# LSTM recurrence rework: input products and bias seeded into the gate PSUM banks through a selection matmul, shorter Vector and Scalar chains per step, and a bias table replicated over partitions

A Trainium2 kernel in raw Bass, reviewed for correctness before it was run.

## The reference

~~~python
import numpy as np
import jax
import jax.numpy as jnp
def _softmax(x, axis=-1):
    return jax.nn.softmax(x, axis=axis)
def _gelu(x):
    return jax.nn.gelu(x, approximate=True)
def _silu(x):
    return jax.nn.silu(x)
def _sigmoid(x):
    return jax.nn.sigmoid(x)
def _layernorm(x, axis=-1, eps=1e-05):
    m = jnp.mean(x, axis=axis, keepdims=True)
    v = jnp.var(x, axis=axis, keepdims=True)
    return (x - m) / jnp.sqrt(v + eps)
def _scatter_add(tgt, idx, src, axis=0):
    return tgt.at[idx].add(src)
def _segment_sum(src, seg, n):
    return jax.ops.segment_sum(src, seg, n)
kernel_name = 'mk_cond_resid_d4_seqx_r2_9fddeb'
def setup_inputs(seed: int=0):
    np.random.seed(seed)
    _w = jnp.asarray
    def _rec_inputs():
        import jax
        import jax.numpy as jnp
        _rk = jax.random.key(seed)
        x = -0.000125 + 0.9999 * jax.random.normal(jax.random.fold_in(_rk, 1), (4, 1024, 512), jnp.float32)
        _lenS = 1024 - jax.random.randint(jax.random.fold_in(_rk, 7), (4,), 0, max(1, 1024 // 4) + 1, jnp.int32)
        _lenS2 = 1024 - jax.random.randint(jax.random.fold_in(_rk, 8), (4,), 0, max(1, 1024 // 4) + 1, jnp.int32)
        cond_1024 = jax.random.uniform(jax.random.fold_in(_rk, 11), (4, 512), jnp.float32, 0.0, 0.999927)
        return (x, cond_1024)
    x, cond_1024 = _rec_inputs()
    def _L0_cond_setup():
        import jax, jax.numpy as jnp
        import numpy as np
        TEMPERATURE = 2.0
        key = jax.random.key(seed)
        k1, k2 = jax.random.split(key)
        B, N, D = (16, 1024, 512)
        x = jax.random.normal(k1, (B, N, D), dtype=jnp.float32)
        random_values = jax.random.uniform(k2, (B, D), dtype=jnp.float32)
        return {'x': x, 'random_values': random_values}
    _L0_cond_all = _L0_cond_setup()
    _L0_cond_in = {k: v for k, v in _L0_cond_all.items() if k in ()}
    del _L0_cond_all
    def _L1_cond_setup():
        import jax, jax.numpy as jnp
        import numpy as np
        N, T, D, H = (64, 256, 512, 512)
        def lstm_scan(x, h0, Wx, Wh, b):
            xW = jnp.einsum('ntd,dg->ntg', x, Wx) + b
            Hdim = h0.shape[1]
            c0 = jnp.zeros_like(h0)
            def step(carry, xw_t):
                prev_h, prev_c = carry
                a = xw_t + prev_h @ Wh
                i = jax.nn.sigmoid(a[:, :Hdim])
                f = jax.nn.sigmoid(a[:, Hdim:2 * Hdim])
                o = jax.nn.sigmoid(a[:, 2 * Hdim:3 * Hdim])
                g = jnp.tanh(a[:, 3 * Hdim:])
                next_c = f * prev_c + i * g
                next_h = o * jnp.tanh(next_c)
                return ((next_h, next_c), next_h)
            _, hs = jax.lax.scan(step, (h0, c0), jnp.swapaxes(xW, 0, 1))
            return jnp.swapaxes(hs, 0, 1)
        key = jax.random.key(seed)
        k1, k2, k3, k4 = jax.random.split(key, 4)
        x = jax.random.normal(k1, (N, T, D), dtype=jnp.float32)
        h0 = jax.random.normal(k2, (N, H), dtype=jnp.float32)
        Wx = jax.random.normal(k3, (D, 4 * H), dtype=jnp.float32) / np.sqrt(D)
        Wh = jax.random.normal(k4, (H, 4 * H), dtype=jnp.float32) / np.sqrt(H)
        b = jnp.zeros((4 * H,), dtype=jnp.float32)
        return {'x': x, 'h0': h0, 'Wx': Wx, 'Wh': Wh, 'b': b}
    _L1_cond_all = _L1_cond_setup()
    _L1_cond_in = {k: v for k, v in _L1_cond_all.items() if k in ('Wx', 'Wh', 'b')}
    del _L1_cond_all
    def _L2_cond_setup():
        import jax, jax.numpy as jnp
        import numpy as np
        EPS = 1e-08
        key = jax.random.key(seed)
        ks = jax.random.split(key, 8)
        B, S, D, H = (8, 1024, 512, 512)
        scale = 1.0 / np.sqrt(D)
        return {'input_seq': jax.random.normal(ks[0], (B, S, D), dtype=jnp.float32), 'initial_hidden': jax.random.normal(ks[1], (B, H), dtype=jnp.float32), 'W_f': jax.random.normal(ks[2], (H, D), dtype=jnp.float32) * scale, 'b_f': jnp.zeros((H,), dtype=jnp.float32), 'W_i': jax.random.normal(ks[3], (H, D), dtype=jnp.float32) * scale, 'b_i': jnp.zeros((H,), dtype=jnp.float32), 'W_h': jax.random.normal(ks[4], (H, D), dtype=jnp.float32) * scale, 'b_h': jnp.zeros((H,), dtype=jnp.float32)}
    _L2_cond_all = _L2_cond_setup()
    _L2_cond_in = {k: v for k, v in _L2_cond_all.items() if k in ('W_f', 'b_f', 'W_i', 'b_i', 'W_h', 'b_h')}
    del _L2_cond_all
    def _L3_cond_setup():
        import jax, jax.numpy as jnp
        import numpy as np
        N, T, D, H = (64, 256, 512, 512)
        key = jax.random.key(seed)
        k1, k2, k3, k4 = jax.random.split(key, 4)
        x = jax.random.normal(k1, (N, T, D), dtype=jnp.float32)
        h0 = jax.random.normal(k2, (N, H), dtype=jnp.float32)
        Wx = jax.random.normal(k3, (D, 4 * H), dtype=jnp.float32) / np.sqrt(D)
        Wh = jax.random.normal(k4, (H, 4 * H), dtype=jnp.float32) / np.sqrt(H)
        b = jnp.zeros((4 * H,), dtype=jnp.float32)
        return {'x': x, 'h0': h0, 'Wx': Wx, 'Wh': Wh, 'b': b}
    _L3_cond_all = _L3_cond_setup()
    _L3_cond_in = {k: v for k, v in _L3_cond_all.items() if k in ('Wx', 'Wh', 'b')}
    del _L3_cond_all
    return {'x': x, 'cond_1024': cond_1024, 'L1_cond_Wx': _L1_cond_in['Wx'], 'L1_cond_Wh': _L1_cond_in['Wh'], 'L1_cond_b': _L1_cond_in['b'], 'L2_cond_W_f': _L2_cond_in['W_f'], 'L2_cond_b_f': _L2_cond_in['b_f'], 'L2_cond_W_i': _L2_cond_in['W_i'], 'L2_cond_b_i': _L2_cond_in['b_i'], 'L2_cond_W_h': _L2_cond_in['W_h'], 'L2_cond_b_h': _L2_cond_in['b_h'], 'L3_cond_Wx': _L3_cond_in['Wx'], 'L3_cond_Wh': _L3_cond_in['Wh'], 'L3_cond_b': _L3_cond_in['b']}
def reference(x, cond_1024, L1_cond_Wx, L1_cond_Wh, L1_cond_b, L2_cond_W_f, L2_cond_b_f, L2_cond_W_i, L2_cond_b_i, L2_cond_W_h, L2_cond_b_h, L3_cond_Wx, L3_cond_Wh, L3_cond_b):
    import jax
    import jax.numpy as jnp
    def _L0_cond_ref(x, random_values):
        import jax, jax.numpy as jnp
        import numpy as np
        TEMPERATURE = 2.0
        ax = jnp.abs(x)
        p = ax / jnp.sum(ax, axis=1, keepdims=True)
        pi = jnp.exp(p * TEMPERATURE)
        thresholds = pi / jnp.sum(pi, axis=1, keepdims=True)
        cum = jnp.cumsum(thresholds, axis=1) + 0.001
        rv = random_values[:, None, :]
        chosen_idx = jnp.sum(cum <= rv, axis=1, keepdims=True)
        gathered = jnp.take_along_axis(ax, chosen_idx, axis=1)
        mask = ax >= gathered
        return x * mask
    def _L1_cond_ref(x, h0, Wx, Wh, b):
        import jax, jax.numpy as jnp
        import numpy as np
        N, T, D, H = (64, 256, 512, 512)
        def lstm_scan(x, h0, Wx, Wh, b):
            xW = jnp.einsum('ntd,dg->ntg', x, Wx) + b
            Hdim = h0.shape[1]
            c0 = jnp.zeros_like(h0)
            def step(carry, xw_t):
                prev_h, prev_c = carry
                a = xw_t + prev_h @ Wh
                i = jax.nn.sigmoid(a[:, :Hdim])
                f = jax.nn.sigmoid(a[:, Hdim:2 * Hdim])
                o = jax.nn.sigmoid(a[:, 2 * Hdim:3 * Hdim])
                g = jnp.tanh(a[:, 3 * Hdim:])
                next_c = f * prev_c + i * g
                next_h = o * jnp.tanh(next_c)
                return ((next_h, next_c), next_h)
            _, hs = jax.lax.scan(step, (h0, c0), jnp.swapaxes(xW, 0, 1))
            return jnp.swapaxes(hs, 0, 1)
        return lstm_scan(x, h0, Wx, Wh, b)
    def _L2_cond_ref(input_seq, initial_hidden, W_f, b_f, W_i, b_i, W_h, b_h):
        import jax, jax.numpy as jnp
        import numpy as np
        EPS = 1e-08
        forget_gate = jax.nn.sigmoid(jnp.einsum('bsd,hd->bsh', input_seq, W_f) + b_f)
        input_gate = jax.nn.sigmoid(jnp.einsum('bsd,hd->bsh', input_seq, W_i) + b_i)
        gate_sum = forget_gate + input_gate + EPS
        forget_norm = forget_gate / gate_sum
        input_norm = input_gate / gate_sum
        candidate = jnp.einsum('bsd,hd->bsh', input_seq, W_h) + b_h
        new_info = input_norm * candidate
        log_ret = jnp.log(forget_norm + EPS)
        log_cumprod = jnp.cumsum(log_ret, axis=1)
        B, _, H = log_cumprod.shape
        padded = jnp.concatenate([jnp.zeros((B, 1, H), dtype=log_cumprod.dtype), log_cumprod], axis=1)
        scaling = jnp.exp(log_cumprod[:, -1:, :] - padded[:, :-1, :])
        hidden = jnp.cumsum(scaling * new_info, axis=1)
        hidden = hidden + jnp.exp(log_cumprod) * initial_hidden[:, None, :]
        return hidden
    def _L3_cond_ref(x, h0, Wx, Wh, b):
        import jax, jax.numpy as jnp
        import numpy as np
        N, T, D, H = (64, 256, 512, 512)
        Hdim = h0.shape[1]
        xW = jnp.einsum('ntd,dg->ntg', x, Wx) + b
        c0 = jnp.zeros_like(h0)
        def step(carry, xw_t):
            prev_h, prev_c = carry
            A = xw_t + prev_h @ Wh
            i = jax.nn.sigmoid(A[:, 0:Hdim])
            f = jax.nn.sigmoid(A[:, Hdim:2 * Hdim])
            o = jax.nn.sigmoid(A[:, 2 * Hdim:3 * Hdim])
            g = jnp.tanh(A[:, 3 * Hdim:4 * Hdim])
            next_c = f * prev_c + i * g
            next_h = o * jnp.tanh(next_c)
            return ((next_h, next_c), next_h)
        _, hs = jax.lax.scan(step, (h0, c0), jnp.swapaxes(xW, 0, 1))
        return jnp.swapaxes(hs, 0, 1)
    x = x + _L0_cond_ref(x, cond_1024)
    x = x + _L1_cond_ref(x, cond_1024, L1_cond_Wx, L1_cond_Wh, L1_cond_b)
    x = x + _L2_cond_ref(x, cond_1024, L2_cond_W_f, L2_cond_b_f, L2_cond_W_i, L2_cond_b_i, L2_cond_W_h, L2_cond_b_h)
    x = x + _L3_cond_ref(x, cond_1024, L3_cond_Wx, L3_cond_Wh, L3_cond_b)
    return x
_drawn_inputs = setup_inputs
def setup_inputs(seed=0):
    import zlib
    import numpy as np
    out = dict(_drawn_inputs(seed))
    spreads = {'L1_cond_b': (0.0, 0.529),
     'L2_cond_b_f': (0.0, 0.8),
     'L2_cond_b_i': (0.0, 0.8),
     'L2_cond_b_h': (0.0, 0.8),
     'L3_cond_b': (0.0, 0.557)}
    factors = {'L2_cond_W_f': 8.0, 'L2_cond_W_i': 8.0, 'L2_cond_W_h': 6.547}
    for name, (base, spread) in spreads.items():
        noise = np.random.default_rng([zlib.crc32(name.encode()), seed]).standard_normal(out[name].shape)
        drawn = base * np.exp(spread * noise) if base else spread * noise
        out[name] = jnp.asarray(drawn.astype(out[name].dtype))
    for name, factor in factors.items():
        out[name] = (out[name] * factor).astype(out[name].dtype)
    return out
~~~

## The kernel before

This version passed the check below.

~~~python
import concourse.bass as bass
from concourse import mybir
from contextlib import ExitStack
F32 = mybir.dt.float32
F16 = mybir.dt.float16
I32 = mybir.dt.int32
ALU = mybir.AluOpType
ACT = mybir.ActivationFunctionType
AX = mybir.AxisListType
B, T, D = 4, 1024, 512
P = 128
NC = D // P
Q = 32
NJ = P // Q
G4 = 4 * D
NG = 4 * NC
TB = T // P
U = 8
UB = U * B
ROUNDS = T // U
XCOLS = T * B
XPAD = XCOLS + UB
H_SCALE = 2.0 ** 12
W_TOP = 2.0 ** 14
BIG = 3.0e38
class Sems:
    def __init__(self, nc, ctx, prefix, names):
        self.h = {n: ctx.enter_context(nc.semaphore(prefix + n)) for n in names.split()}
    def __getitem__(self, n):
        return self.h[n]
def load_and_sparsify(nc, m, x, cond, biases1):
    with ExitStack() as ctx:
        s = Sems(nc, ctx, "a_", "x0 x1 x2 x3 cond small id0 tp cpv cps one absd recs recl expd thd zs cum le edge "
                                "hot gat gate2 msk upd recp")
        tp = [ctx.enter_context(nc.psum_tensor(f"tp{i}", [P, 512], F32)) for i in range(4)]
        xin = m.xb_all[:, 0:B * TB * D].rearrange("p (n d) -> p n d", d=D)
        w = [m.scratch[:, i * T:(i + 1) * T] for i in range(14)]
        ax, pi, th, cu = w[0:2], w[2:4], w[4], w[5]
        mk = m.scratch[:, 6 * T:6 * T + T + 1]
        dd, gj, gm = w[8], w[9], w[10:12]
        ones = w[12]
        sm = m.small
        n_tiles = B * NC
        block = ctx.enter_context(nc.Block())
        def col(k, n):
            return sm[:, k * n_tiles + n:k * n_tiles + n + 1]
        def xt(n):
            b, c = divmod(n, NC)
            return m.xa[:, c, 0:XCOLS].rearrange("p (t b) -> p b t", b=B)[:, b, :]
        @block.sync
        def _(sp):
            for b in range(B):
                sp.dma_start(xin[:, b * TB:(b + 1) * TB, :],
                             x[b].rearrange("(n p) d -> p n d", p=P)).then_inc(s[f"x{b}"], 16)
            with nc.allow_non_contiguous_dma(reason="small vectors, features to partitions"):
                for c in range(NC):
                    sp.dma_start(m.cond[:, c, :], cond[:, c * P:(c + 1) * P].rearrange("b p -> p b")).then_inc(s["cond"], 16)
                for dst, src in biases1:
                    sp.dma_start(dst, src).then_inc(s["small"], 16)
            sp.wait_ge(s["small"], 16 * len(biases1))
        @block.gpsimd
        def _(pool):
            nc.gpsimd.memset(m.ident[:], 0.0).then_inc(s["id0"], 1)
            pool.wait_ge(s["id0"], 1)
            nc.gpsimd.affine_select(out=m.ident[:], in_=m.ident[:], compare_op=ALU.not_equal, fill=1.0,
                                    base=0, pattern=[[-1, P]], channel_multiplier=1).then_inc(s["id0"], 1)
            nc.gpsimd.memset(m.eps[:], 1e-8)
            nc.gpsimd.memset(m.xa[:, :, XCOLS:XPAD], 0.0).then_inc(s["one"], 1)
            for n in range(n_tiles):
                pool.wait_ge(s["msk"], n + 1)
                nc.gpsimd.tensor_tensor(xt(n), xt(n), gm[n % 2], ALU.mult).then_inc(s["upd"], 1)
        @block.tensor
        def _(pe):
            pe.wait_ge(s["id0"], 2)
            for n in range(B * TB):
                if n % TB == 0:
                    pe.wait_ge(s[f"x{n // TB}"], 16)
                if n >= 4:
                    pe.wait_ge(s["cpv"] if n % 2 == 0 else s["cps"], (n - 4) // 2 + 1)
                for c in range(NC):
                    last = nc.tensor.transpose(tp[n % 4][:, c * P:(c + 1) * P], xin[:, n, c * P:(c + 1) * P], m.ident[:])
                last.then_inc(s["tp"], 1)
        def out_of(n):
            b, tb = divmod(n, TB)
            dst = m.xa[:, :, 0:XCOLS].rearrange("p c (t b) -> p c b t", b=B)[:, :, b, tb * P:(tb + 1) * P]
            return dst, tp[n % 4][:].rearrange("p (c t) -> p c t", c=NC)
        @block.scalar
        def _(act):
            def absolute(n):
                if n % NC == 0:
                    act.wait_ge(s["cpv"], (n // NC + 1) * TB // 2)
                    act.wait_ge(s["cps"], (n // NC + 1) * TB // 2)
                if n >= 2:
                    act.wait_ge(s["msk"], n - 1)
                nc.scalar.activation(ax[n % 2], xt(n), ACT.Abs, accum_out=col(0, n)).then_inc(s["absd"], 1)
            def exponential(n):
                act.wait_ge(s["recs"], n + 1)
                if n >= 2:
                    act.wait_ge(s["thd"], n - 1)
                nc.scalar.activation(pi[n % 2], ax[n % 2], ACT.Exp, scale=col(2, n), accum_out=col(3, n)).then_inc(s["expd"], 1)
            for b in range(B):
                for n in range(b * TB + 1, (b + 1) * TB, 2):
                    act.wait_ge(s["tp"], n + 1)
                    dst, src = out_of(n)
                    nc.scalar.activation(dst, src, ACT.Copy).then_inc(s["cps"], 1)
                for n in range(b * NC, (b + 1) * NC):
                    absolute(n)
                    if n >= 1:
                        exponential(n - 1)
            exponential(n_tiles - 1)
        @block.vector
        def _(dve):
            nc.vector.memset(ones, 1.0).then_inc(s["zs"], 1)
            nc.vector.memset(mk[:, 0:1], 1.0).then_inc(s["zs"], 1)
            dve.wait_ge(s["zs"], 2)
            dve.wait_ge(s["cond"], 16 * NC)
            def reciprocal(n):
                dve.wait_ge(s["absd"], n + 1)
                nc.vector.reciprocal(col(1, n), col(0, n)).then_inc(s["recl"], 1)
                dve.wait_ge(s["recl"], n + 1)
                nc.vector.tensor_scalar(col(2, n), col(1, n), 2.0, None, ALU.mult).then_inc(s["recs"], 1)
            def tile(n):
                b, c = divmod(n, NC)
                rv = m.cond[:, c, b:b + 1]
                dve.wait_ge(s["expd"], n + 1)
                nc.vector.reciprocal(col(4, n), col(3, n)).then_inc(s["recp"], 1)
                dve.wait_ge(s["recp"], n + 1)
                nc.vector.tensor_scalar(th, pi[n % 2], col(4, n), None, ALU.mult).then_inc(s["thd"], 1)
                dve.wait_ge(s["thd"], n + 1)
                nc.vector.tensor_tensor_scan(cu, ones, th, 0.0, ALU.mult, ALU.add).then_inc(s["cum"], 1)
                dve.wait_ge(s["cum"], n + 1)
                nc.vector.tensor_scalar(mk[:, 1:T + 1], cu, 0.001, rv, ALU.add, ALU.is_le).then_inc(s["le"], 1)
                dve.wait_ge(s["le"], n + 1)
                nc.vector.tensor_tensor(dd, mk[:, 0:T], mk[:, 1:T + 1], ALU.subtract).then_inc(s["hot"], 1)
                dve.wait_ge(s["hot"], n + 1)
                nc.vector.tensor_tensor_reduce(out=gj, in0=dd, in1=ax[n % 2], scale=1.0, scalar=0.0, op0=ALU.mult,
                                               op1=ALU.add, accum_out=col(5, n)).then_inc(s["gat"], 1)
                dve.wait_ge(s["gat"], n + 1)
                nc.vector.scalar_tensor_tensor(col(6, n), mk[:, T:T + 1], BIG, col(5, n), ALU.mult, ALU.add).then_inc(s["gate2"], 1)
                dve.wait_ge(s["gate2"], n + 1)
                if n >= 2:
                    dve.wait_ge(s["upd"], n - 1)
                nc.vector.tensor_scalar(gm[n % 2], ax[n % 2], col(6, n), 1.0, ALU.is_ge, ALU.add).then_inc(s["msk"], 1)
            for b in range(B):
                for n in range(b * TB, (b + 1) * TB, 2):
                    dve.wait_ge(s["tp"], n + 1)
                    dst, src = out_of(n)
                    nc.vector.tensor_copy(dst, src).then_inc(s["cpv"], 1)
                for n in range(b * NC, (b + 1) * NC):
                    reciprocal(n)
                    if n >= 1:
                        tile(n - 1)
            tile(n_tiles - 1)
def lstm(nc, m, tag, xt, wx_sb, w16, wx, wh, bias, rounds=ROUNDS, also_load=()):
    with ExitStack() as ctx:
        s = Sems(nc, ctx, tag, "wh wx ready amax amaxall e2 e2c rcp sc hi lo h0 init xc xw xwt h gif o trg tro s1 pre s1o preo "
                               "next g ifd os fc ig c tc hh hhi xadd zero")
        sbt = lambda n, shape, dt=F32: ctx.enter_context(nc.sbuf_tensor(tag + n, shape, dt))
        pst = lambda n: ctx.enter_context(nc.psum_tensor(tag + n, [P, 512], F32))
        H = sbt("H", [P, 2, NC, 2 * B], F16)
        HH = sbt("HH", [P, U, NC * B])
        XC = sbt("XC", [P, NC, UB])
        XW = sbt("XW", [P, NG, UB])
        GT = sbt("GT", [P, 3 * NC, Q])
        OT = sbt("OT", [P, NC, Q])
        T1 = sbt("T1", [P, 3 * NC, B])
        T1O = sbt("T1O", [P, NC, B])
        PRE = sbt("PRE", [P, 3, NC * B])
        PREO = sbt("PREO", [P, NC * B])
        SG = sbt("SG", [P, NC * B])
        SIF = sbt("SIF", [P, 2, NC * B])
        SO = sbt("SO", [P, NC * B])
        FC = sbt("FC", [P, NC * B])
        IG = sbt("IG", [P, NC * B])
        C = sbt("C", [P, NC * B])
        TC = sbt("TC", [P, NC * B])
        amax, amaxall, e2, rcp, sc, inv = (sbt(n, [P, 1]) for n in ("amax", "amaxall", "e2", "rcp", "sc", "inv"))
        PG, PO, PX = pst("PG"), pst("PO"), pst("PX")
        stage = m.scratch[:, 0:NC * G4].rearrange("p (k n) -> p k n", k=NC)
        block = ctx.enter_context(nc.Block())
        tile_cols = lambda w, k, j, lo, hi: w[:, k, :].rearrange("p (gc j i) -> p gc j i", j=NJ, i=Q)[:, lo:hi, j, :]
        by_unit = lambda a: a.rearrange("p (c b) -> p c b", b=B)
        def gates_first(dst, src, sp, sem):
            v = src.rearrange("(k p) n -> p k n", p=P)
            sp.dma_start(dst[:, :, 0:D], v[:, :, 3 * D:]).then_inc(sem, 16)
            sp.dma_start(dst[:, :, D:], v[:, :, 0:3 * D]).then_inc(sem, 16)
        @block.sync
        def _(sp):
            gates_first(stage, wh, sp, s["wh"])
            gates_first(wx_sb, wx, sp, s["wx"])
            for dst, src in also_load:
                sp.dma_start(dst, src).then_inc(s["next"], 16)
            if also_load:
                sp.wait_ge(s["next"], 16 * len(also_load))
        @block.gpsimd
        def _(pool):
            nc.gpsimd.memset(HH[:], 0.0).then_inc(s["xadd"], 1)
            nc.gpsimd.tensor_copy(XC[:], xt[:, :, 0:UB]).then_inc(s["xc"], 1)
            pool.wait_ge(s["amax"], 1)
            nc.gpsimd.partition_all_reduce(amaxall[:], amax[:], P, bass.bass_isa.ReduceOp.max).then_inc(s["amaxall"], 1)
            with pool.Fori(0, rounds) as r:
                pool.wait_ge(s["xw"], r + 1)
                nc.gpsimd.tensor_copy(XC[:], xt[:, :, bass.ds((r + 1) * UB, UB)]).then_inc(s["xc"], 1)
                pool.wait_ge(s["h"], r * U + (U + 1))
                for c in range(NC):
                    here = xt[:, c, bass.ds(r * UB, UB)].rearrange("p (u b) -> p u b", b=B)
                    last = nc.gpsimd.tensor_tensor(here, here, HH[:].rearrange("p u (c b) -> p u c b", b=B)[:, :, c, :], ALU.add)
                last.then_inc(s["xadd"], 1)
        @block.tensor
        def _(pe):
            def x_product(n):
                k, half = divmod(n, 2)
                lo, hi = half * (NG // 2), (half + 1) * (NG // 2)
                for j in range(NJ):
                    last = nc.tensor.matmul(PX[Q * j:Q * j + UB, lo * Q:hi * Q], XC[:, k, :], tile_cols(wx_sb, k, j, lo, hi),
                                            start=(n == 0), stop=(n == U - 1), skip_group_check=True)
                return last
            pe.wait_ge(s["wx"], 32)
            pe.wait_ge(s["xc"], 1)
            for n in range(U):
                last = x_product(n)
            pe.wait_ge(s["wh"], 32)
            for k in range(NC):
                for j in range(NJ):
                    last = nc.tensor.matmul(PX[Q * j:Q * j + B, :], m.cond[:, k, :], tile_cols(stage, k, j, 0, NG),
                                            start=False, stop=True, skip_group_check=True)
            last.then_inc(s["xw"], 1)
            pe.wait_ge(s["zero"], 1)
            pe.wait_ge(s["lo"], NC * NJ)
            pe.wait_ge(s["hi"], NC)
            with pe.Fori(0, rounds) as r:
                for u in range(U):
                    now = pe.snap(r * U + (u + 1))
                    pe.wait_ge(s["h"], now)
                    for bank, lo, hi, done in ((PG, 0, 3 * D // NJ, "gif"), (PO, 3 * D // NJ, D, "o")):
                        for k in range(NC):
                            for part in range(2):
                                for j in range(NJ):
                                    last = nc.tensor.matmul(bank[Q * j:Q * j + 2 * B, 0:hi - lo], H[:, u % 2, k, :],
                                                            w16[:, part, k, j, lo:hi], start=(k == 0 and part == 0),
                                                            stop=(k == NC - 1 and part == 1))
                        last.then_inc(s[done], 1)
                    if u == 0:
                        pe.wait_ge(s["xc"], r + 2)
                        pe.wait_ge(s["xwt"], r + 1)
                    last = x_product(u)
                last.then_inc(s["xw"], 1)
        @block.scalar
        def _(act):
            act.wait_ge(s["wh"], 32)
            act.wait_ge(s["sc"], 1)
            for k in range(NC):
                for j in range(NJ):
                    last = nc.scalar.activation(w16[:, 0, k, j, :].rearrange("p (gc i) -> p gc i", i=Q),
                                                tile_cols(stage, k, j, 0, NG), ACT.Copy, scale=sc[:])
                last.then_inc(s["hi"], 1)
            with act.Fori(0, rounds) as r:
                for u in range(U):
                    now = act.snap(r * U + (u + 1))
                    act.wait_ge(s["pre"], now)
                    nc.scalar.activation(SG[:], PRE[:, 0, :], ACT.Tanh).then_inc(s["g"], 1)
                    nc.scalar.activation(SIF[:], PRE[:, 1:3, :], ACT.Sigmoid).then_inc(s["ifd"], 1)
                    act.wait_ge(s["c"], now)
                    nc.scalar.activation(TC[:], C[:], ACT.Tanh).then_inc(s["tc"], 1)
                    act.wait_ge(s["preo"], now)
                    nc.scalar.activation(SO[:], PREO[:], ACT.Sigmoid).then_inc(s["os"], 1)
        @block.vector
        def _(dve):
            for bank in (PG, PO):
                last = nc.vector.memset(bank[:], 0.0)
            nc.vector.memset(C[:], 0.0).then_inc(s["zero"], 1)
            dve.wait_ge(s["wh"], 32)
            nc.vector.tensor_reduce(amax[:], stage, AX.XY, ALU.max, apply_absolute_value=True).then_inc(s["amax"], 1)
            dve.wait_ge(s["amaxall"], 1)
            nc.vector.tensor_scalar(e2[:].bitcast(I32), amaxall[:].bitcast(I32), 0x7F800000, None, ALU.bitwise_and).then_inc(s["e2"], 1)
            dve.wait_ge(s["e2"], 1)
            nc.vector.tensor_scalar(e2[:], e2[:], 2.0 ** -80, 2.0 ** 80, ALU.max, ALU.min).then_inc(s["e2c"], 1)
            dve.wait_ge(s["e2c"], 1)
            nc.vector.reciprocal(rcp[:], e2[:]).then_inc(s["rcp"], 1)
            dve.wait_ge(s["rcp"], 1)
            nc.vector.tensor_scalar(sc[:], rcp[:], W_TOP, None, ALU.mult).then_inc(s["sc"], 1)
            nc.vector.tensor_scalar(inv[:], e2[:], 1.0 / (W_TOP * H_SCALE), None, ALU.mult).then_inc(s["rcp"], 1)
            dve.wait_ge(s["sc"], 1)
            for k in range(NC):
                dve.wait_ge(s["hi"], k + 1)
                for j in range(NJ):
                    view = lambda part: w16[:, part, k, j, :].rearrange("p (gc i) -> p gc i", i=Q)
                    nc.vector.scalar_tensor_tensor(view(1), tile_cols(stage, k, j, 0, NG), sc[:], view(0),
                                                   ALU.mult, ALU.subtract).then_inc(s["lo"], 1)
            dve.wait_ge(s["zero"], 1)
            dve.wait_ge(s["rcp"], 2)
            nc.vector.memset(H[:], 0.0).then_inc(s["h"], 1)
            sums = (("s1", "pre"), ("s1o", "preo"))
            with dve.Fori(0, rounds) as r:
                for u in range(U):
                    now = dve.snap(r * U + (u + 1))
                    if u == 0:
                        dve.wait_ge(s["xw"], r + 1)
                        nc.vector.transpose(XW[:].rearrange("p g n -> p (g n)"), PX[:]).then_inc(s["xwt"], 1)
                        dve.wait_ge(s["xwt"], r + 1)
                        nc.vector.tensor_tensor(XW[:], XW[:], bias[:].rearrange("p (g o) -> p g o", o=1).broadcast_to([P, NG, UB]),
                                                ALU.add).then_inc(s["init"], 1)
                    def pre_activation(t, xw, part, out, group):
                        nc.vector.scalar_tensor_tensor(part, t[:, :, B:2 * B], inv[:], xw, ALU.mult, ALU.add).then_inc(s[sums[group][0]], 1)
                        dve.wait_ge(s[sums[group][0]], now)
                        nc.vector.scalar_tensor_tensor(out, t[:, :, 0:B], inv[:], part, ALU.mult, ALU.add).then_inc(s[sums[group][1]], 1)
                    xw = XW[:, :, u * B:(u + 1) * B]
                    dve.wait_ge(s["gif"], now)
                    nc.vector.transpose(GT[:].rearrange("p g n -> p (g n)"), PG[:, 0:3 * NC * Q]).then_inc(s["trg"], 1)
                    if u == 0:
                        dve.wait_ge(s["init"], r + 1)
                    dve.wait_ge(s["trg"], now)
                    pre_activation(GT, xw[:, 0:3 * NC, :], T1[:], PRE[:].rearrange("p g (c b) -> p (g c) b", b=B), 0)
                    dve.wait_ge(s["o"], now)
                    nc.vector.transpose(OT[:].rearrange("p g n -> p (g n)"), PO[:, 0:NC * Q]).then_inc(s["tro"], 1)
                    dve.wait_ge(s["ifd"], now)
                    nc.vector.tensor_tensor(FC[:], SIF[:, 1, :], C[:], ALU.mult).then_inc(s["fc"], 1)
                    dve.wait_ge(s["g"], now)
                    nc.vector.tensor_tensor(IG[:], SIF[:, 0, :], SG[:], ALU.mult).then_inc(s["ig"], 1)
                    dve.wait_ge(s["fc"], now)
                    dve.wait_ge(s["ig"], now)
                    nc.vector.tensor_tensor(C[:], FC[:], IG[:], ALU.add).then_inc(s["c"], 1)
                    dve.wait_ge(s["tro"], now)
                    pre_activation(OT, xw[:, 3 * NC:, :], T1O[:], by_unit(PREO[:]), 1)
                    dve.wait_ge(s["tc"], now)
                    dve.wait_ge(s["os"], now)
                    if u == 0:
                        dve.wait_ge(s["xadd"], r + 1)
                    nxt = H[:, (u + 1) % 2]
                    nc.vector.tensor_tensor(HH[:, u, :], SO[:], TC[:], ALU.mult).then_inc(s["hh"], 1)
                    nc.vector.scalar_tensor_tensor(nxt[:, :, 0:B], by_unit(SO[:]), H_SCALE, by_unit(TC[:]), ALU.mult, ALU.mult).then_inc(s["hhi"], 1)
                    dve.wait_ge(s["hh"], now)
                    dve.wait_ge(s["hhi"], now)
                    nc.vector.scalar_tensor_tensor(nxt[:, :, B:2 * B], by_unit(HH[:, u, :]), H_SCALE, nxt[:, :, 0:B],
                                                   ALU.mult, ALU.subtract).then_inc(s["h"], 1)
            dve.wait_ge(s["xw"], rounds + 1)
            dve.wait_ge(s["xadd"], rounds + 1)
def gated_scan(nc, m, biases2, pad):
    with ExitStack() as ctx:
        s = Sems(nc, ctx, "g_", "tw cw z f i gs rg fn inm ni ln one lc ex0 ex1 sn hid sum out small")
        sbt = lambda n, shape, dt=F32: ctx.enter_context(nc.sbuf_tensor("g_" + n, shape, dt))
        banks = [ctx.enter_context(nc.psum_tensor(f"g_z{i}", [P, 512], F32)) for i in range(8)]
        TBB = P * B
        natural = m.natural_weights()
        wt = m.scratch[:, 0:3 * NC * D].rearrange("p (w k h) -> p w k h", w=3, k=NC)
        F = sbt("F", [P, 2, TBB])
        I = sbt("I", [P, 2, TBB])
        GS = sbt("GS", [P, TBB])
        LC = sbt("LC", [P, 2, T + 1])
        ones = sbt("ones", [P, 1])
        ni_buf = [m.scratch[:, 3 * NC * D + i * XCOLS:3 * NC * D + (i + 1) * XCOLS] for i in range(2)]
        items = [(c, n) for c in range(NC + 1) for n in range(TB)]
        block = ctx.enter_context(nc.Block())
        row = lambda a, b: a.rearrange("p (t b) -> p b t", b=B)[:, b, :]
        lr = lambda c: m.xb[:, c, 0:XCOLS]
        def blocks_and_scans(on_block, on_first, on_second):
            for c, n in items:
                if c < NC:
                    on_block(c, n, c * TB + n)
                if c > 0:
                    q = (c - 1) * B + n // 2
                    (on_second if n % 2 else on_first)(c - 1, n // 2, q)
        @block.sync
        def _(sp):
            with nc.allow_non_contiguous_dma(reason="small vectors, features to partitions"):
                for dst, src in biases2:
                    sp.dma_start(dst, src).then_inc(s["small"], 16)
            sp.wait_ge(s["small"], 16 * len(biases2))
        @block.gpsimd
        def _(pool):
            nc.gpsimd.memset(pad, 0.0)
            for q in range(NC * B):
                c, b = divmod(q, B)
                pool.wait_ge(s["sum"], q + 1)
                nc.gpsimd.tensor_tensor(row(lr(c), b), row(lr(c), b), row(m.xa[:, c, 0:XCOLS], b), ALU.add).then_inc(s["out"], 1)
        @block.tensor
        def _(pe):
            for n in range(3 * NC):
                w, k = divmod(n, NC)
                if n >= 8:
                    pe.wait_ge(s["cw"], n - 7)
                for h in range(NC):
                    last = nc.tensor.transpose(banks[n % 8][:, h * P:(h + 1) * P], natural[:, w * NC + h, k * P:(k + 1) * P], m.ident[:])
                last.then_inc(s["tw"], 1)
            pe.wait_ge(s["cw"], 3 * NC)
            for n in range(NC * TB):
                c, blk = divmod(n, TB)
                if n >= 2:
                    pe.wait_ge(s["f"], n - 1)
                    pe.wait_ge(s["i"], n - 1)
                    pe.wait_ge(s["ni"], n - 1)
                for w in range(3):
                    for k in range(NC):
                        last = nc.tensor.matmul(banks[w * 2 + n % 2][:], wt[:, w, k, c * P:(c + 1) * P],
                                                m.xa[:, k, blk * TBB:(blk + 1) * TBB], start=(k == 0), stop=(k == NC - 1))
                    last.then_inc(s["z"], 1)
        @block.scalar
        def _(act):
            act.wait_ge(s["small"], 16 * len(biases2))
            def gates(c, blk, n):
                act.wait_ge(s["z"], 3 * n + 1)
                if n >= 2:
                    act.wait_ge(s["ni"], n - 1)
                nc.scalar.activation(F[:, n % 2], banks[n % 2][:], ACT.Sigmoid, bias=m.bias2[:, 0, c:c + 1]).then_inc(s["f"], 1)
                act.wait_ge(s["z"], 3 * n + 2)
                nc.scalar.activation(I[:, n % 2], banks[2 + n % 2][:], ACT.Sigmoid, bias=m.bias2[:, 1, c:c + 1]).then_inc(s["i"], 1)
                act.wait_ge(s["fn"], n + 1)
                nc.scalar.activation(lr(c)[:, blk * TBB:(blk + 1) * TBB], F[:, n % 2], ACT.Ln, bias=m.eps[:]).then_inc(s["ln"], 1)
            def exponentials(c, b, q):
                act.wait_ge(s["lc"], q + 1)
                lc = LC[:, q % 2]
                nc.scalar.activation(row(lr(c), b), lc[:, 0:T], ACT.Exp, scale=-1.0, bias=lc[:, T:T + 1]).then_inc(s["ex0"], 1)
                act.wait_ge(s["ex0"], q + 1)
                nc.scalar.activation(lc[:, 1:T + 1], lc[:, 1:T + 1], ACT.Exp).then_inc(s["ex1"], 1)
            blocks_and_scans(gates, exponentials, lambda c, b, q: None)
        @block.vector
        def _(dve):
            nc.vector.memset(ones[:], 1.0).then_inc(s["one"], 1)
            nc.vector.memset(LC[:, :, 0:1], 0.0).then_inc(s["one"], 1)
            for n in range(3 * NC):
                w, k = divmod(n, NC)
                dve.wait_ge(s["tw"], n + 1)
                nc.vector.tensor_copy(wt[:, w, k, :], banks[n % 8][:]).then_inc(s["cw"], 1)
            dve.wait_ge(s["one"], 2)
            dve.wait_ge(s["small"], 16 * len(biases2))
            running = ones[:].broadcast_to([P, T])
            def ratios(c, blk, n):
                f, i = F[:, n % 2], I[:, n % 2]
                dve.wait_ge(s["f"], n + 1)
                dve.wait_ge(s["i"], n + 1)
                nc.vector.scalar_tensor_tensor(GS[:], f, 1e-8, i, ALU.add, ALU.add).then_inc(s["gs"], 1)
                dve.wait_ge(s["gs"], n + 1)
                nc.vector.reciprocal(GS[:], GS[:]).then_inc(s["rg"], 1)
                dve.wait_ge(s["rg"], n + 1)
                nc.vector.tensor_tensor(f, f, GS[:], ALU.mult).then_inc(s["fn"], 1)
                nc.vector.tensor_tensor(i, i, GS[:], ALU.mult).then_inc(s["inm"], 1)
                dve.wait_ge(s["inm"], n + 1)
                dve.wait_ge(s["z"], 3 * n + 3)
                if blk == 0 and c >= 2:
                    dve.wait_ge(s["hid"], (c - 1) * B)
                nc.vector.scalar_tensor_tensor(ni_buf[c % 2][:, blk * TBB:(blk + 1) * TBB], banks[4 + n % 2][:],
                                               m.bias2[:, 2, c:c + 1], i, ALU.add, ALU.mult).then_inc(s["ni"], 1)
            def log_scan(c, b, q):
                dve.wait_ge(s["ln"], (c + 1) * TB)
                if q >= 2:
                    dve.wait_ge(s["sum"], q - 1)
                nc.vector.tensor_tensor_scan(LC[:, q % 2, 1:T + 1], running, row(lr(c), b), 0.0, ALU.mult, ALU.add).then_inc(s["lc"], 1)
            def hidden_scan(c, b, q):
                ni = row(ni_buf[c % 2], b)
                dve.wait_ge(s["ni"], (c + 1) * TB)
                dve.wait_ge(s["ex0"], q + 1)
                nc.vector.tensor_tensor(ni, ni, row(lr(c), b), ALU.mult).then_inc(s["sn"], 1)
                dve.wait_ge(s["sn"], q + 1)
                nc.vector.tensor_tensor_scan(row(lr(c), b), running, ni, 0.0, ALU.mult, ALU.add).then_inc(s["hid"], 1)
                dve.wait_ge(s["hid"], q + 1)
                dve.wait_ge(s["ex1"], q + 1)
                nc.vector.scalar_tensor_tensor(row(lr(c), b), LC[:, q % 2, 1:T + 1], m.cond[:, c, b:b + 1], row(lr(c), b),
                                               ALU.mult, ALU.add).then_inc(s["sum"], 1)
            blocks_and_scans(ratios, log_scan, hidden_scan)
def store(nc, m, out):
    with ExitStack() as ctx:
        s = Sems(nc, ctx, "s_", "tp cpv cps out")
        tp = [ctx.enter_context(nc.psum_tensor(f"s_tp{i}", [P, 512], F32)) for i in range(8)]
        xo = m.xa_all[:, 0:B * TB * D].rearrange("p (n d) -> p n d", d=D)
        block = ctx.enter_context(nc.Block())
        @block.tensor
        def _(pe):
            for n in range(B * TB):
                b, tb = divmod(n, TB)
                if n >= 8:
                    pe.wait_ge(s["cpv"] if n % 2 == 0 else s["cps"], (n - 8) // 2 + 1)
                for c in range(NC):
                    src = m.xb[:, c, 0:XCOLS].rearrange("p (t b) -> p b t", b=B)[:, b, tb * P:(tb + 1) * P]
                    last = nc.tensor.transpose(tp[n % 8][:, c * P:(c + 1) * P], src, m.ident[:])
                last.then_inc(s["tp"], 1)
        @block.vector
        def _(dve):
            for n in range(0, B * TB, 2):
                dve.wait_ge(s["tp"], n + 1)
                nc.vector.tensor_copy(xo[:, n, :], tp[n % 8][:]).then_inc(s["cpv"], 1)
        @block.scalar
        def _(act):
            for n in range(1, B * TB, 2):
                act.wait_ge(s["tp"], n + 1)
                nc.scalar.activation(xo[:, n, :], tp[n % 8][:], ACT.Copy).then_inc(s["cps"], 1)
        @block.sync
        def _(sp):
            for n in range(0, B * TB, 2):
                b, tb = divmod(n, TB)
                sp.wait_ge(s["cpv"], n // 2 + 1)
                sp.wait_ge(s["cps"], n // 2 + 1)
                sp.dma_start(out[b, tb * P:(tb + 2) * P, :].rearrange("(n p) d -> p n d", p=P), xo[:, n:n + 2, :]).then_inc(s["out"], 16)
            sp.wait_ge(s["out"], 16 * (B * TB // 2))
class Memory:
    def __init__(self, nc, ctx):
        sbt = lambda n, shape: ctx.enter_context(nc.sbuf_tensor(n, shape, F32))
        self.xa_all = sbt("xa", [P, NC * XPAD])
        self.xb_all = sbt("xb", [P, NC * XPAD])
        self.scratch = sbt("scratch", [P, 14 * T])
        self.xa = self.xa_all[:].rearrange("p (c n) -> p c n", c=NC)
        self.xb = self.xb_all[:].rearrange("p (c n) -> p c n", c=NC)
        self.ident = sbt("ident", [P, P])
        self.cond = sbt("cond", [P, NC, B])
        self.bias1 = sbt("bias1", [P, NG])
        self.bias3 = sbt("bias3", [P, NG])
        self.bias2 = sbt("bias2", [P, 3, NC])
        self.eps = sbt("eps", [P, 1])
        self.small = sbt("small", [P, 7 * B * NC])
    def natural_weights(self):
        return self.scratch[:, NC * G4:NC * G4 + 3 * NC * D].rearrange("p (n d) -> p n d", d=D)
    def lstm_weights(self, region):
        half = NC * G4
        fp32 = region[:, 0:half].rearrange("p (k n) -> p k n", k=NC)
        parts = region[:, half:2 * half].bitcast(F16).rearrange("p (s k j n) -> p s k j n", s=2, k=NC, j=NJ)
        return fp32, parts
def program(nc, x, cond, wx1, wh1, b1, wf, bf, wi, bi, wh, bh, wx3, wh3, b3, out):
    with ExitStack() as ctx:
        m = Memory(nc, ctx)
        def lstm_bias(dst, b):
            v = b.rearrange("(g p) -> p g", p=P)
            return [(dst[:, 0:NC], v[:, 3 * NC:]), (dst[:, NC:], v[:, 0:3 * NC])]
        units = lambda b: b.rearrange("(c p) -> p c", p=P)
        load_and_sparsify(nc, m, x, cond, lstm_bias(m.bias1, b1) + lstm_bias(m.bias3, b3))
        fp32, parts = m.lstm_weights(m.xb_all)
        natural = m.natural_weights()
        lstm(nc, m, "p_", m.xa, fp32, parts, wx1, wh1, m.bias1,
             also_load=[(natural[:, w * NC:(w + 1) * NC, :], a.rearrange("(h p) d -> p h d", p=P)) for w, a in enumerate((wf, wi, wh))])
        gated_scan(nc, m, [(m.bias2[:, w, :], units(b)) for w, b in enumerate((bf, bi, bh))], m.xb[:, :, XCOLS:XPAD])
        fp32, parts = m.lstm_weights(m.xa_all)
        lstm(nc, m, "q_", m.xb, fp32, parts, wx3, wh3, m.bias3)
        store(nc, m, out)
_INS = ['x', 'cond_1024', 'L1_cond_Wx', 'L1_cond_Wh', 'L1_cond_b', 'L2_cond_W_f', 'L2_cond_b_f', 'L2_cond_W_i',
        'L2_cond_b_i', 'L2_cond_W_h', 'L2_cond_b_h', 'L3_cond_Wx', 'L3_cond_Wh', 'L3_cond_b']
def kernel(**inputs):
    import numpy as _np
    import concourse.bacc as _bacc
    from concourse import mybir as _mybir
    from concourse.bass_utils import run_bass_kernel_spmd as _run
    nc = _bacc.Bacc("TRN2", target_bir_lowering=False, num_devices=1)
    arrays, args = {}, []
    for name in _INS:
        a = _np.ascontiguousarray(inputs[name])
        arrays[f"in_{name}_dram"] = a
        args.append(nc.dram_tensor(f"in_{name}_dram", a.shape, _mybir.dt.from_np(a.dtype), kind="ExternalInput").ap())
    args.append(nc.dram_tensor("out_0_dram", (B, T, D), _mybir.dt.float32, kind="ExternalOutput").ap())
    program(nc, *args)
    r = _run(nc, [arrays], core_ids=[0])
    return r.results[0]["out_0_dram"]
~~~

## The change

The change shortens the serial chain of each LSTM step. The input product plus bias is kept in `XR` in PSUM row layout, and a scaled selector `SEL` seeds `PG` and `PO` with the right rows through the TensorEngine, so the recurrent matmuls accumulate on top. The Vector engine then needs one fused add-and-scale per gate group instead of two dependent operations. The Scalar engine issues the output gate's sigmoid before the cell tanh, and several same-engine semaphores are dropped.

~~~diff
--- before.py
+++ after.py
@@ -152,30 +152,30 @@
                         tile(n - 1)
             tile(n_tiles - 1)
 def lstm(nc, m, tag, xt, wx_sb, w16, wx, wh, bias, rounds=ROUNDS, also_load=()):
     with ExitStack() as ctx:
-        s = Sems(nc, ctx, tag, "wh wx ready amax amaxall e2 e2c rcp sc hi lo h0 init xc xw xwt h gif o trg tro s1 pre s1o preo "
+        s = Sems(nc, ctx, tag, "xr sel0 sel1 sel wh wx ready amax amaxall e2 e2c rcp sc hi lo h0 init xc xw xwt h gif o trg tro s1 pre s1o preo "
                                "next g ifd os fc ig c tc hh hhi xadd zero")
         sbt = lambda n, shape, dt=F32: ctx.enter_context(nc.sbuf_tensor(tag + n, shape, dt))
         pst = lambda n: ctx.enter_context(nc.psum_tensor(tag + n, [P, 512], F32))
         H = sbt("H", [P, 2, NC, 2 * B], F16)
         HH = sbt("HH", [P, U, NC * B])
         XC = sbt("XC", [P, NC, UB])
-        XW = sbt("XW", [P, NG, UB])
+        XR = sbt("XR", [P, NG * Q])
+        SEL = sbt("SEL", [P, U, NJ, 2 * B])
         GT = sbt("GT", [P, 3 * NC, Q])
         OT = sbt("OT", [P, NC, Q])
-        T1 = sbt("T1", [P, 3 * NC, B])
-        T1O = sbt("T1O", [P, NC, B])
         PRE = sbt("PRE", [P, 3, NC * B])
         PREO = sbt("PREO", [P, NC * B])
         SG = sbt("SG", [P, NC * B])
         SIF = sbt("SIF", [P, 2, NC * B])
         SO = sbt("SO", [P, NC * B])
         FC = sbt("FC", [P, NC * B])
         IG = sbt("IG", [P, NC * B])
+        junk = sbt("junk", [P, 2])
         C = sbt("C", [P, NC * B])
         TC = sbt("TC", [P, NC * B])
-        amax, amaxall, e2, rcp, sc, inv = (sbt(n, [P, 1]) for n in ("amax", "amaxall", "e2", "rcp", "sc", "inv"))
+        outv, amax, amaxall, e2, rcp, sc, inv = (sbt(n, [P, 1]) for n in ("outv", "amax", "amaxall", "e2", "rcp", "sc", "inv"))
         PG, PO, PX = pst("PG"), pst("PO"), pst("PX")
         stage = m.scratch[:, 0:NC * G4].rearrange("p (k n) -> p k n", k=NC)
         block = ctx.enter_context(nc.Block())
         tile_cols = lambda w, k, j, lo, hi: w[:, k, :].rearrange("p (gc j i) -> p gc j i", j=NJ, i=Q)[:, lo:hi, j, :]
@@ -195,8 +195,12 @@
         @block.gpsimd
         def _(pool):
             nc.gpsimd.memset(HH[:], 0.0).then_inc(s["xadd"], 1)
             nc.gpsimd.tensor_copy(XC[:], xt[:, :, 0:UB]).then_inc(s["xc"], 1)
+            nc.gpsimd.memset(SEL[:], 0.0).then_inc(s["sel0"], 1)
+            pool.wait_ge(s["sel0"], 1)
+            nc.gpsimd.affine_select(out=SEL[:, :, :, 0:B], in_=SEL[:, :, :, 0:B], compare_op=ALU.not_equal, fill=1.0, base=0,
+                                    pattern=[[-B, U], [-Q, NJ], [-1, B]], channel_multiplier=1).then_inc(s["sel1"], 1)
             pool.wait_ge(s["amax"], 1)
             nc.gpsimd.partition_all_reduce(amaxall[:], amax[:], P, bass.bass_isa.ReduceOp.max).then_inc(s["amaxall"], 1)
             with pool.Fori(0, rounds) as r:
                 pool.wait_ge(s["xw"], r + 1)
@@ -214,8 +218,13 @@
                 for j in range(NJ):
                     last = nc.tensor.matmul(PX[Q * j:Q * j + UB, lo * Q:hi * Q], XC[:, k, :], tile_cols(wx_sb, k, j, lo, hi),
                                             start=(n == 0), stop=(n == U - 1), skip_group_check=True)
                 return last
+            def seed(u, bank, lo, hi):
+                for j in range(NJ):
+                    last = nc.tensor.matmul(bank[Q * j:Q * j + 2 * B, 0:(hi - lo) * Q], SEL[:, u, j, :], XR[:, lo * Q:hi * Q],
+                                            start=True, stop=False, skip_group_check=True)
+                return last
             pe.wait_ge(s["wx"], 32)
             pe.wait_ge(s["xc"], 1)
             for n in range(U):
                 last = x_product(n)
@@ -227,8 +236,12 @@
             last.then_inc(s["xw"], 1)
             pe.wait_ge(s["zero"], 1)
             pe.wait_ge(s["lo"], NC * NJ)
             pe.wait_ge(s["hi"], NC)
+            pe.wait_ge(s["sel"], 1)
+            pe.wait_ge(s["xr"], 1)
+            seed(0, PG, 0, 3 * NC)
+            seed(0, PO, 3 * NC, NG)
             with pe.Fori(0, rounds) as r:
                 for u in range(U):
                     now = pe.snap(r * U + (u + 1))
                     pe.wait_ge(s["h"], now)
@@ -236,16 +249,25 @@
                         for k in range(NC):
                             for part in range(2):
                                 for j in range(NJ):
                                     last = nc.tensor.matmul(bank[Q * j:Q * j + 2 * B, 0:hi - lo], H[:, u % 2, k, :],
-                                                            w16[:, part, k, j, lo:hi], start=(k == 0 and part == 0),
-                                                            stop=(k == NC - 1 and part == 1))
+                                                            w16[:, part, k, j, lo:hi], start=False,
+                                                            stop=(k == NC - 1 and part == 1), skip_group_check=True)
                         last.then_inc(s[done], 1)
                     if u == 0:
                         pe.wait_ge(s["xc"], r + 2)
-                        pe.wait_ge(s["xwt"], r + 1)
-                    last = x_product(u)
-                last.then_inc(s["xw"], 1)
+                    if u < U - 1:
+                        x_product(u)
+                    if u == U - 2:
+                        x_product(U - 1)
+                    if u == U - 1:
+                        pe.wait_ge(s["xr"], r + 2)
+                    pe.wait_ge(s["trg"], now)
+                    seed((u + 1) % U, PG, 0, 3 * NC)
+                    pe.wait_ge(s["tro"], now)
+                    last = seed((u + 1) % U, PO, 3 * NC, NG)
+                    if u == U - 2:
+                        last.then_inc(s["xw"], 1)
         @block.scalar
         def _(act):
             act.wait_ge(s["wh"], 32)
             act.wait_ge(s["sc"], 1)
@@ -257,14 +279,14 @@
             with act.Fori(0, rounds) as r:
                 for u in range(U):
                     now = act.snap(r * U + (u + 1))
                     act.wait_ge(s["pre"], now)
+                    nc.scalar.activation(SIF[:], PRE[:, 1:3, :], ACT.Sigmoid).then_inc(s["ifd"], 1)
                     nc.scalar.activation(SG[:], PRE[:, 0, :], ACT.Tanh).then_inc(s["g"], 1)
-                    nc.scalar.activation(SIF[:], PRE[:, 1:3, :], ACT.Sigmoid).then_inc(s["ifd"], 1)
+                    act.wait_ge(s["preo"], now)
+                    nc.scalar.activation(SO[:], PREO[:], ACT.Sigmoid)
                     act.wait_ge(s["c"], now)
                     nc.scalar.activation(TC[:], C[:], ACT.Tanh).then_inc(s["tc"], 1)
-                    act.wait_ge(s["preo"], now)
-                    nc.scalar.activation(SO[:], PREO[:], ACT.Sigmoid).then_inc(s["os"], 1)
         @block.vector
         def _(dve):
             for bank in (PG, PO):
                 last = nc.vector.memset(bank[:], 0.0)
@@ -280,61 +302,55 @@
             dve.wait_ge(s["rcp"], 1)
             nc.vector.tensor_scalar(sc[:], rcp[:], W_TOP, None, ALU.mult).then_inc(s["sc"], 1)
             nc.vector.tensor_scalar(inv[:], e2[:], 1.0 / (W_TOP * H_SCALE), None, ALU.mult).then_inc(s["rcp"], 1)
             dve.wait_ge(s["sc"], 1)
+            nc.vector.tensor_scalar(outv[:], sc[:], H_SCALE, None, ALU.mult).then_inc(s["rcp"], 1)
+            dve.wait_ge(s["rcp"], 3)
+            dve.wait_ge(s["sel1"], 1)
+            nc.vector.tensor_scalar(SEL[:].rearrange("p u j m -> p (u j m)"), SEL[:].rearrange("p u j m -> p (u j m)"), outv[:], None,
+                                    ALU.mult).then_inc(s["sel"], 1)
             for k in range(NC):
                 dve.wait_ge(s["hi"], k + 1)
                 for j in range(NJ):
                     view = lambda part: w16[:, part, k, j, :].rearrange("p (gc i) -> p gc i", i=Q)
                     nc.vector.scalar_tensor_tensor(view(1), tile_cols(stage, k, j, 0, NG), sc[:], view(0),
                                                    ALU.mult, ALU.subtract).then_inc(s["lo"], 1)
             dve.wait_ge(s["zero"], 1)
-            dve.wait_ge(s["rcp"], 2)
+            dve.wait_ge(s["rcp"], 3)
             nc.vector.memset(H[:], 0.0).then_inc(s["h"], 1)
-            sums = (("s1", "pre"), ("s1o", "preo"))
+            dve.wait_ge(s["xw"], 1)
+            nc.vector.tensor_tensor(XR[:], PX[:], bias[:], ALU.add).then_inc(s["xr"], 1)
             with dve.Fori(0, rounds) as r:
                 for u in range(U):
                     now = dve.snap(r * U + (u + 1))
-                    if u == 0:
-                        dve.wait_ge(s["xw"], r + 1)
-                        nc.vector.transpose(XW[:].rearrange("p g n -> p (g n)"), PX[:]).then_inc(s["xwt"], 1)
-                        dve.wait_ge(s["xwt"], r + 1)
-                        nc.vector.tensor_tensor(XW[:], XW[:], bias[:].rearrange("p (g o) -> p g o", o=1).broadcast_to([P, NG, UB]),
-                                                ALU.add).then_inc(s["init"], 1)
-                    def pre_activation(t, xw, part, out, group):
-                        nc.vector.scalar_tensor_tensor(part, t[:, :, B:2 * B], inv[:], xw, ALU.mult, ALU.add).then_inc(s[sums[group][0]], 1)
-                        dve.wait_ge(s[sums[group][0]], now)
-                        nc.vector.scalar_tensor_tensor(out, t[:, :, 0:B], inv[:], part, ALU.mult, ALU.add).then_inc(s[sums[group][1]], 1)
-                    xw = XW[:, :, u * B:(u + 1) * B]
+                    if u == U - 1:
+                        dve.wait_ge(s["xw"], r + 2)
+                        nc.vector.tensor_tensor(XR[:], PX[:], bias[:], ALU.add).then_inc(s["xr"], 1)
                     dve.wait_ge(s["gif"], now)
                     nc.vector.transpose(GT[:].rearrange("p g n -> p (g n)"), PG[:, 0:3 * NC * Q]).then_inc(s["trg"], 1)
-                    if u == 0:
-                        dve.wait_ge(s["init"], r + 1)
                     dve.wait_ge(s["trg"], now)
-                    pre_activation(GT, xw[:, 0:3 * NC, :], T1[:], PRE[:].rearrange("p g (c b) -> p (g c) b", b=B), 0)
+                    nc.vector.tensor_tensor_reduce(out=PRE[:].rearrange("p g (c b) -> p (g c) b", b=B), in0=GT[:, :, 0:B], in1=GT[:, :, B:2 * B],
+                                            scale=inv[:], scalar=0.0, op0=ALU.add, op1=ALU.add, accum_out=junk[:, 0:1]).then_inc(s["pre"], 1)
                     dve.wait_ge(s["o"], now)
                     nc.vector.transpose(OT[:].rearrange("p g n -> p (g n)"), PO[:, 0:NC * Q]).then_inc(s["tro"], 1)
                     dve.wait_ge(s["ifd"], now)
-                    nc.vector.tensor_tensor(FC[:], SIF[:, 1, :], C[:], ALU.mult).then_inc(s["fc"], 1)
+                    nc.vector.tensor_tensor(FC[:], SIF[:, 1, :], C[:], ALU.mult)
                     dve.wait_ge(s["g"], now)
                     nc.vector.tensor_tensor(IG[:], SIF[:, 0, :], SG[:], ALU.mult).then_inc(s["ig"], 1)
-                    dve.wait_ge(s["fc"], now)
+                    dve.wait_ge(s["tro"], now)
+                    nc.vector.tensor_tensor_reduce(out=by_unit(PREO[:]), in0=OT[:, :, 0:B], in1=OT[:, :, B:2 * B],
+                                            scale=inv[:], scalar=0.0, op0=ALU.add, op1=ALU.add, accum_out=junk[:, 1:2]).then_inc(s["preo"], 1)
                     dve.wait_ge(s["ig"], now)
                     nc.vector.tensor_tensor(C[:], FC[:], IG[:], ALU.add).then_inc(s["c"], 1)
-                    dve.wait_ge(s["tro"], now)
-                    pre_activation(OT, xw[:, 3 * NC:, :], T1O[:], by_unit(PREO[:]), 1)
                     dve.wait_ge(s["tc"], now)
-                    dve.wait_ge(s["os"], now)
                     if u == 0:
                         dve.wait_ge(s["xadd"], r + 1)
                     nxt = H[:, (u + 1) % 2]
-                    nc.vector.tensor_tensor(HH[:, u, :], SO[:], TC[:], ALU.mult).then_inc(s["hh"], 1)
+                    nc.vector.tensor_tensor(HH[:, u, :], SO[:], TC[:], ALU.mult)
                     nc.vector.scalar_tensor_tensor(nxt[:, :, 0:B], by_unit(SO[:]), H_SCALE, by_unit(TC[:]), ALU.mult, ALU.mult).then_inc(s["hhi"], 1)
-                    dve.wait_ge(s["hh"], now)
                     dve.wait_ge(s["hhi"], now)
                     nc.vector.scalar_tensor_tensor(nxt[:, :, B:2 * B], by_unit(HH[:, u, :]), H_SCALE, nxt[:, :, 0:B],
                                                    ALU.mult, ALU.subtract).then_inc(s["h"], 1)
-            dve.wait_ge(s["xw"], rounds + 1)
             dve.wait_ge(s["xadd"], rounds + 1)
 def gated_scan(nc, m, biases2, pad):
     with ExitStack() as ctx:
         s = Sems(nc, ctx, "g_", "tw cw z f i gs rg fn inm ni ln one lc ex0 ex1 sn hid sum out small")
@@ -500,10 +516,10 @@
         self.xa = self.xa_all[:].rearrange("p (c n) -> p c n", c=NC)
         self.xb = self.xb_all[:].rearrange("p (c n) -> p c n", c=NC)
         self.ident = sbt("ident", [P, P])
         self.cond = sbt("cond", [P, NC, B])
-        self.bias1 = sbt("bias1", [P, NG])
-        self.bias3 = sbt("bias3", [P, NG])
+        self.bias1 = sbt("bias1", [P, NG * Q])
+        self.bias3 = sbt("bias3", [P, NG * Q])
         self.bias2 = sbt("bias2", [P, 3, NC])
         self.eps = sbt("eps", [P, 1])
         self.small = sbt("small", [P, 7 * B * NC])
     def natural_weights(self):
@@ -516,10 +532,15 @@
 def program(nc, x, cond, wx1, wh1, b1, wf, bf, wi, bi, wh, bh, wx3, wh3, b3, out):
     with ExitStack() as ctx:
         m = Memory(nc, ctx)
         def lstm_bias(dst, b):
-            v = b.rearrange("(g p) -> p g", p=P)
-            return [(dst[:, 0:NC], v[:, 3 * NC:]), (dst[:, NC:], v[:, 0:3 * NC])]
+            pairs = []
+            for j in range(NJ):
+                v = b.rearrange("(o gc j i) -> j o gc i", o=1, j=NJ, i=Q)[j]
+                rows = dst[Q * j:Q * (j + 1), :].rearrange("p (gc i) -> p gc i", i=Q)
+                pairs.append((rows[:, 0:NC, :], v[:, 3 * NC:, :].broadcast_to([Q, NC, Q])))
+                pairs.append((rows[:, NC:, :], v[:, 0:3 * NC, :].broadcast_to([Q, 3 * NC, Q])))
+            return pairs
         units = lambda b: b.rearrange("(c p) -> p c", p=P)
         load_and_sparsify(nc, m, x, cond, lstm_bias(m.bias1, b1) + lstm_bias(m.bias3, b3))
         fp32, parts = m.lstm_weights(m.xb_all)
         natural = m.natural_weights()
~~~

## The check

The check is the build for the chip, then a run in the instruction-level simulator with its race detector on. The run must end, and the outputs must be finite and agree with the reference within bounds. The ways it can end:

A. it passes
B. a data race: two accesses to the same memory (SBUF, PSUM or DRAM) that nothing orders, a PSUM bank conflict among them
C. a semaphore race: a wait that different increments can meet, or an increment or clear that is not ordered with a wait and can change what the wait sees
D. deadlock or hang: instructions wait on each other for ever, whether the build finds the cycle, the simulator stops, or the run times out
E. NaN or inf turns up in an output or on the way
F. wrong values: finite, but they differ from the reference by more than the check allows
G. a read of memory that was never written or still holds another tile's data, or an access out of bounds
H. the build refuses the kernel: no space, an operand or instruction that the hardware rules do not allow, or a check of the builder such as low-precision accumulation
I. the chip stops the program with an error

## The review, before the run

**SBUF capacity (least trusted).** The biases grow from `[P, NG]` to `[P, NG * Q]`, which is 64 to 2048 bytes per partition each. They live in `Memory`, so they stay allocated through every phase.

- Persistent bytes per partition: `xa` and `xb` take 2 × 4·4128·4 = 132096 and `scratch` takes 57344. `ident` is 512, `cond` 64, the two biases 4096, `bias2` 48, `eps` 4 and `small` 448. The sum is 194612.
- `lstm` adds about 7.1 KB, giving roughly 201.7 KB, which fits.
- `gated_scan` is unchanged: `F` 4096, `I` 4096, `GS` 2048, `LC` 2·1025·4 = 8200, `ones` 4, together 18444.
- The peak is 194612 + 18444 = 213056 bytes. The old peak was 209088.

The Trainium skill's SBUF page gives 224 KiB active less 16 KiB of descriptor scratch, about 208 KiB, which is 212992 bytes. The new peak is 64 bytes over, before any alignment padding or builder constants. After `GS`, 8140 bytes remain and `LC` asks for 8200. Nothing in the diff shrinks `gated_scan` or `scratch`. The `scratch` tensor is fully used there: 6144 + 2·4096 = 14·1024 words. The only escape is a usable size somewhat above 208 KiB.

**PX, XR and xw/xr counts.**
- `xw` is 1 after the prologue and rises once per round at `u == U - 2`, on the last seed that reads the old `XR`.
- The Vector engine waits `xw >= r + 2` at `u == U - 1`, then rewrites `XR`. This orders both the PX read and the XR overwrite.
- PE waits `xr >= r + 2` before seeding the next round, so `x_product(0)` of that round cannot overwrite PX early.
- The pool copy of `XC` waits `xw >= r + 1`, and PE waits `xc >= r + 2`. The counts match for all 128 rounds, and the last copy lands in the pad.

**PG and PO.** PE seeds `PG` after `trg >= now` and `PO` after `tro >= now`. The Vector engine reads after `gif` and `o`. Each seed has `start=True` per 32-partition quadrant, and the recurrent matmuls use `start=False`, so they accumulate. Unused rows keep the memset zeros. The extra final seed is never read, and later use of those banks begins with PE writes.

**Deadlock.** The Scalar order is SIF, SG, SO, TC. The Vector order is PRE, FC, IG, PREO, C, then the wait on `tc`. `preo` precedes `c` on both sides, so there is no cycle.

**Dropped semaphores.** FC is covered by the later `ig`, HH by `hhi`, and SO by `tc`, each through in-order completion on one engine. The passing version already relied on this with four activations per `hi` increment. PRE, PREO, SIF, SO and C are each overwritten only after their readers are waited on.

**Layout.** `SEL` is one where p = 32j + 4u + b, which matches PX row `Q*j + n`. The bias view `(o gc j i)` fills rows 32j..32j+31 with the same gate rotation as the weights. All 128 rows and 512 columns of `XR` are written before use, and all of `SEL` is cleared first.

**Numerics.** `outv` is `sc * H_SCALE`, the inverse of `inv`. Both are powers of two, so seeding and unscaling cancel.

**Smaller doubts.** `tensor_tensor_reduce` now gets `scale=inv[:]`, a per-partition operand, where the passing code used a float. It also uses `op0=ALU.add`. If the builder takes only an immediate, that is another refusal; if scale applies to `in0` alone, values would be wrong. The three-dimensional `affine_select` pattern and the partition-broadcast DRAM source look legal.

The semaphores and data flow close; the byte total does not.

Chances: A 0.14, B 0.03, C 0.01, D 0.01, E 0.01, F 0.04, G 0.01, H 0.74, I 0.01.

Forecast: H.

## The result

The version was refused by the build.

~~~text
AssertionError: ran out of SBUF while allocating tensor g_LC (dt.float32[128, 2, 1025]); need 8200B, have 7936B (base=221408, top=229344)
  line 567, in kernel: program(nc, *args)
  line 549, in program: gated_scan(nc, m, [(m.bias2[:, w, :], units(b)) for w, b in enumerate((bf, bi, bh))], m.xb[:, :, XCOLS:XPAD])
  line 365, in gated_scan: LC = sbt("LC", [P, 2, T + 1])
  line 357, in <lambda>: sbt = lambda n, shape, dt=F32: ctx.enter_context(nc.sbuf_tensor("g_" + n, shape, dt))
~~~

## Why

**The fault.** The lines that cause it are in `Memory`:

`self.bias1 = sbt("bias1", [P, NG * Q])`
`self.bias3 = sbt("bias3", [P, NG * Q])`

`NG` is 16 and `Q` is 32, so each tensor grows from 16 to 512 float32 words per partition, from 64 to 2048 bytes. The two together add 3968 bytes. Tensors of `Memory` stay allocated in every phase, including `gated_scan`, which uses neither of them and already needed the most private SBUF.

**The arithmetic of the message.** Tensor sizes per partition before `g_LC` are:
- persistent tensors: 194612 bytes;
- `F`, `I` and `GS`: 4096 + 4096 + 2048 = 10240 bytes.

The sum is 204852. The tool reports `base=221408`, which is 16556 higher: 16384 for the 16 KiB descriptor scratch, plus 172. Rounding `eps` and `bias2` up to 32-byte multiples would explain 44 of the 172; the other 128 are not explained by anything shown. The upper end, `top=229344`, is 32 bytes below 224 KiB.

That leaves 229344 − 221408 = 7936 bytes. `LC = sbt("LC", [P, 2, T + 1])` needs 2 · 1025 · 4 = 8200, so it is 264 bytes short, and `ones` was still to come. With the old biases the same base would be 3968 lower, at 217440, leaving 11904. That agrees with the earlier version's pass.

The traceback passes through line 549, the call of `gated_scan`. The calls of `load_and_sparsify` and of the first `lstm` had therefore returned. The new `XR` and `SEL` fitted, and they are released when `lstm` leaves its `ExitStack`, so they play no part in this total.

**Repair.** No repair is shown. A minimal one uses the fact that `bias1` is dead once the first `lstm` ends. `GS` is `[P, TBB]` with `TBB` = `P * B` = 512, the same shape and dtype as `bias1`. In `gated_scan`, replace

`GS = sbt("GS", [P, TBB])`

by `GS = m.bias1` (not run). This would free 2048 bytes: on these figures `base` would fall to 219360 and 9984 bytes would remain, enough for `LC` and `ones`. It would cure the shortage and not silence a check. The overwrite relies on the same separation of phases by `Block` that `scratch` already depends on. A further saving would be one shared bias tensor; if `GS` uses it too, `b3` must be loaded after `gated_scan` has finished with it (not run).

**Unrelated lines.** The seeding matmuls, the reordered Scalar chain, the dropped semaphores, `tensor_tensor_reduce` and the replicated DMA views in `lstm_bias` did not cause this message. The replicated layout is only the reason for the larger bias shape.

**Not settled.** The build stopped while the kernel was still being traced. Tracing of the first `lstm` raised no error, so its call with `scale=inv[:]` was accepted at that point. Later build checks, races, the accumulation onto the seed and the numerical result were never reached.

## On a chip

The limit is real and not only a checker's rule: `LC` placed at the reported base would end at 221408 + 8200 = 229608, which is 232 bytes beyond the 224 KiB (229376 bytes) that the Trainium skill's SBUF page gives as active on trn2, with an unbacked address hole above. Because the build refuses, no program reaches a chip, and what an access there would do is not shown.

## The review in hindsight

The review was right, in letter and in cause. The deciding step was to charge the larger biases to the phase that does not use them: "They live in `Memory`, so they stay allocated through every phase", followed by the sum for `gated_scan`, a function the diff does not touch. It also named `LC` as the tensor that would not fit.

Its margin was thinner than the real one. It put 8140 bytes free after `GS` where the tool had 7936, a difference of 204. Of these, 172 lie below the base, beyond the tensor sizes and the 16 KiB scratch, and 32 at the top. The review did say that its total came "before any alignment padding or builder constants", and such overhead can only deepen a shortage.

The doubt about `scale=inv[:]` in `tensor_tensor_reduce` did not lead to a refusal while the first `lstm` was traced. Its values remain untested.

## What to carry to other kernels

When a tensor that lives for the whole program grows, add up SBUF per partition again for every phase, above all the one with the largest private buffers, even if the change does not touch it. Replicating a small table over partitions puts more of its values in each partition, and a table that lives for the whole program costs that size in every phase: here two tables went from 64 to 2048 bytes per partition each and left a different phase 264 bytes short for `LC`. Count the 16 KiB descriptor scratch and leave room for padding, since the sum of tensor sizes is only a lower bound. Before adding space, look for a dead persistent tensor that the tight phase can use again, and check that its last reads are ordered before the first overwrite.
